# Rescheduled prologue, adjacency and x prefetch on the sync queue, and a split layernorm tail across Vector, GpSimd and Scalar in a raw-semaphore relational graph layer

A Trainium2 kernel in raw Bass, reviewed for correctness before it was run.

## The reference

~~~python
import numpy as np
import jax
import jax.numpy as jnp
def _softmax(x, axis=-1):
    return jax.nn.softmax(x, axis=axis)
def _gelu(x):
    return jax.nn.gelu(x, approximate=True)
def _silu(x):
    return jax.nn.silu(x)
def _sigmoid(x):
    return jax.nn.sigmoid(x)
def _layernorm(x, axis=-1, eps=1e-05):
    m = jnp.mean(x, axis=axis, keepdims=True)
    v = jnp.var(x, axis=axis, keepdims=True)
    return (x - m) / jnp.sqrt(v + eps)
def _scatter_add(tgt, idx, src, axis=0):
    return tgt.at[idx].add(src)
def _segment_sum(src, seg, n):
    return jax.ops.segment_sum(src, seg, n)
kernel_name = 'mk_adj_resnorm_d1_adj_r2_f619af'
def setup_inputs(seed: int=0):
    np.random.seed(seed)
    _w = jnp.asarray
    def _rec_inputs():
        import jax
        import jax.numpy as jnp
        _gk = jax.random.key(seed)
        x = -0.0002928 + 1 * jax.random.normal(jax.random.fold_in(_gk, 1), (8, 1024, 128), jnp.float32)
        _w = (1.0 + jnp.arange(1024, dtype=jnp.float32)) ** (-0.5)
        _w = _w / _w.mean()
        _pij = jnp.clip(0.015625 * _w[:, None] * _w[None, :], 0.0, 1.0)
        _a = jax.random.uniform(jax.random.fold_in(_gk, 2), (8, 1024, 1024)) < _pij
        adj = _a.astype(jnp.int32)
        return (x, adj)
    x, adj = _rec_inputs()
    def _L0_gnn_setup():
        import jax, jax.numpy as jnp
        import numpy as np
        B, N, D_IN, D_OUT, R = (8, 1024, 128, 128, 4)
        key = jax.random.key(seed)
        k1, k2, k3, k4 = jax.random.split(key, 4)
        x = jax.random.normal(k1, (B, N, D_IN), dtype=jnp.float32)
        adj = jnp.zeros((1,), dtype=jnp.float32)
        relation = jax.random.randint(k2, (B, N, N), 0, R + 1, dtype=jnp.int32)
        weight = jax.random.normal(k3, (R, D_IN, D_OUT), dtype=jnp.float32) * 0.05
        bias = jax.random.normal(k4, (D_OUT,), dtype=jnp.float32) * 0.05
        return {'x': x, 'adj': adj, 'relation': relation, 'weight': weight, 'bias': bias}
    _L0_gnn_all = _L0_gnn_setup()
    _L0_gnn_in = {k: v for k, v in _L0_gnn_all.items() if k in ('adj', 'weight', 'bias')}
    del _L0_gnn_all
    return {'x': x, 'adj': adj, 'L0_gnn_adj': _L0_gnn_in['adj'], 'L0_gnn_weight': _L0_gnn_in['weight'], 'L0_gnn_bias': _L0_gnn_in['bias']}
def reference(x, adj, L0_gnn_adj, L0_gnn_weight, L0_gnn_bias):
    import jax
    import jax.numpy as jnp
    def _L0_gnn_ref(x, adj, relation, weight, bias):
        import jax, jax.numpy as jnp
        import numpy as np
        B, N, D_IN, D_OUT, R = (8, 1024, 128, 128, 4)
        rel_ids = jnp.arange(1, weight.shape[0] + 1, dtype=relation.dtype)
        masks = (relation[None] == rel_ids[:, None, None, None]).astype(x.dtype)
        h = jnp.einsum('rbnm,bmd->rbnd', masks, x)
        y = jnp.einsum('rbnd,rdo->bno', h, weight)
        return y + bias
    x = _layernorm(x + _L0_gnn_ref(x, L0_gnn_adj, adj, L0_gnn_weight, L0_gnn_bias), axis=-1)
    return x
_drawn_inputs = setup_inputs
def setup_inputs(seed=0):
    import zlib
    import numpy as np
    out = dict(_drawn_inputs(seed))
    spreads = {}
    factors = {}
    for name, (base, spread) in spreads.items():
        noise = np.random.default_rng([zlib.crc32(name.encode()), seed]).standard_normal(out[name].shape)
        drawn = base * np.exp(spread * noise) if base else spread * noise
        out[name] = jnp.asarray(drawn.astype(out[name].dtype))
    for name, factor in factors.items():
        out[name] = (out[name] * factor).astype(out[name].dtype)
    return out
~~~

## The kernel before

This version passed the check below.

~~~python
import concourse.bass as bass
from concourse import mybir
from contextlib import ExitStack
Q = 4
LANES = 32
WORD = 4
CH = 4
PARTS = 3
ONE_BITS = 0x38
OTHER_BITS = 0xFFFFFFFF ^ (ONE_BITS * 0x01010101)
def relational_layer(nc, x, adj, weight, bias, out):
    fp32, bf16, fp8 = mybir.dt.float32, mybir.dt.bfloat16, mybir.dt.float8e4
    i32, u32 = mybir.dt.int32, mybir.dt.uint32
    ALU, ACT, AX = mybir.AluOpType, mybir.ActivationFunctionType, mybir.AxisListType
    B, N, D = x.shape
    R = weight.shape[0]
    P = Q * LANES
    MQ = N // Q
    J = MQ // (WORD * LANES)
    TILES = J * WORD
    ROWS = N // CH
    G = ROWS // LANES
    CHUNKS = CH * B
    NADJ = 2 * CH
    LEAD = NADJ - 2
    NMASK = 4
    NBANK = 4
    BANK = 512
    EPS = 1e-5
    FINISH_AFTER = 1
    PROJECT_AFTER = 1
    x_p = x.rearrange("b (p t) d -> b p (t d)", p=P)
    out_p = out.rearrange("b (p t) d -> b p (t d)", p=P)
    adj_q = adj.rearrange("b (c g i) (q m) -> b c q i g m", c=CH, i=LANES, q=Q)
    ctx = ExitStack()
    with ctx:
        def sb(name, shape, dt):
            return ctx.enter_context(nc.sbuf_tensor(name, shape, dt))
        def pb(name, shape, dt):
            return ctx.enter_context(nc.psum_tensor(name, shape, dt))
        def sem(name):
            return ctx.enter_context(nc.semaphore(name))
        adj_sb = sb("adj_sb", [P, NADJ, G, MQ], i32)
        mask = sb("mask", [P, NMASK, G, MQ], fp8)
        maskT = sb("maskT", [P, NMASK, G, J, LANES, WORD], fp8)
        x_sb = sb("x_sb", [P, 2, TILES, D], fp32)
        x_rest = sb("x_rest", [P, TILES, D], fp32)
        x_part = sb("x_part", [P, 2, PARTS, TILES, D], bf16)
        x_bias = sb("x_bias", [P, 2, TILES, D], fp32)
        h_sb = sb("h_sb", [P, 2, TILES, P], fp32)
        h_all = sb("h_all", [P, R, TILES, P], fp32)
        w_sb = sb("w_sb", [P, R, D], fp32)
        bias_sb = sb("bias_sb", [P, D], fp32)
        total = sb("total", [P, 2, TILES, D], fp32)
        stats = sb("stats", [P, 2, TILES, 6], fp32)
        small = sb("small", [P, 7, TILES], fp32)
        power = sb("power", [P, TILES], fp32)
        scale = sb("scale", [P, 2, TILES], fp32)
        shift = sb("shift", [P, 2, TILES], fp32)
        out_sb = sb("out_sb", [P, B, TILES, D], fp32)
        seen = sb("seen", [P, G * MQ // WORD], u32)
        above = sb("above", [P, 2], fp32)
        scratch = sb("scratch", [P, 1], fp32)
        ones = sb("ones", [P, 1], fp32)
        act_warm = sb("act_warm", [P, 1], fp32)
        flag = sb("flag", [1, 1], i32)
        h_ps = pb("h_ps", [P, NBANK, BANK], fp32)
        y_ps = pb("y_ps", [P, 2, TILES, D], fp32)
        weights_loaded = sem("weights_loaded")
        bias_loaded = sem("bias_loaded")
        const_set = sem("const_set")
        x_loaded = [sem(f"x_loaded{s}") for s in range(2)]
        adj_loaded = [sem(f"adj_loaded{s}") for s in range(NADJ)]
        masked = sem("masked")
        collected = sem("collected")
        transposed = sem("transposed")
        coarse = sem("coarse")
        rest_made = sem("rest_made")
        middle = sem("middle")
        x_split = sem("x_split")
        biased = sem("biased")
        multiplied = sem("multiplied")
        h_copied = sem("h_copied")
        projected = sem("projected")
        added = sem("added")
        measured = sem("measured")
        scaled = sem("scaled")
        scale_step = sem("scale_step")
        normed = sem("normed")
        stored = sem("stored")
        flag_step = sem("flag_step")
        flag_counted = sem("flag_counted")
        flag_ready = sem("flag_ready")
        g_loaded = sem("g_loaded")
        g_coarse = sem("g_coarse")
        g_rest_made = sem("g_rest_made")
        g_middle = sem("g_middle")
        g_split = sem("g_split")
        g_masked = sem("g_masked")
        g_transposed = sem("g_transposed")
        g_multiplied = sem("g_multiplied")
        g_h_copied = sem("g_h_copied")
        g_projected = sem("g_projected")
        g_added = sem("g_added")
        g_measured = sem("g_measured")
        g_scaled = sem("g_scaled")
        g_scale_step = sem("g_scale_step")
        g_normed = sem("g_normed")
        g_stored = sem("g_stored")
        ALL = slice(0, TILES)
        HALF = [slice(0, TILES // 2), slice(TILES // 2, TILES)]
        def flat(tiles):
            return tiles.rearrange("p t d -> p (t d)")
        def load_adj(eng, b, ch, slot, quadrants, done):
            for q in quadrants:
                eng.dma_start(adj_sb[q * LANES:(q + 1) * LANES, slot], adj_q[b, ch, q]).then_inc(done, 16)
        def load_x(eng, b, slot, done):
            eng.dma_start(flat(x_sb[:, slot]), x_p[b]).then_inc(done, 16)
        def store(eng, b, place, tiles, done):
            eng.dma_start(out_p[b][:, tiles.start * D:tiles.stop * D], flat(out_sb[:, place, tiles])).then_inc(done, 16)
        def round_coarse(slot, done):
            nc.vector.tensor_copy(flat(x_part[:, slot, 0]), flat(x_sb[:, slot])).then_inc(done, 1)
        def take_rest(slot, done):
            nc.gpsimd.tensor_tensor(flat(x_rest), flat(x_sb[:, slot]), flat(x_part[:, slot, 0]),
                                    ALU.subtract).then_inc(done, 1)
        def round_middle(slot, done):
            nc.vector.tensor_copy(flat(x_part[:, slot, 1]), flat(x_rest)).then_inc(done, 1)
        def take_fine(slot, done):
            nc.gpsimd.tensor_tensor(flat(x_part[:, slot, 2]), flat(x_rest), flat(x_part[:, slot, 1]),
                                    ALU.subtract).then_inc(done, 1)
        def add_bias(slot, done):
            nc.gpsimd.tensor_tensor(x_bias[:, slot], x_sb[:, slot],
                                    bias_sb[:, :].unsqueeze(1).to_broadcast([P, TILES, D]), ALU.add).then_inc(done, 1)
        def row_scales(pool, slot, tiles, step, base, done):
            st = stats[:, slot, tiles]
            m0, m1, s0, s1 = st[:, :, 1], st[:, :, 4], st[:, :, 2], st[:, :, 5]
            mean2, diff, devs, diff_sq, within_4, var_4, half_scale = (small[:, n, tiles] for n in range(7))
            nc.gpsimd.tensor_tensor(mean2, m0, m1, ALU.add)
            nc.gpsimd.tensor_tensor(diff, m0, m1, ALU.subtract)
            nc.gpsimd.tensor_tensor(devs, s0, s1, ALU.add).then_inc(step, 1)
            pool.wait_ge(step, base + 1)
            nc.gpsimd.tensor_tensor(diff_sq, diff, diff, ALU.mult)
            nc.gpsimd.tensor_scalar(within_4, devs, 4.0 / D, 4.0 * EPS, ALU.mult, ALU.add).then_inc(step, 1)
            pool.wait_ge(step, base + 2)
            nc.gpsimd.tensor_tensor(var_4, diff_sq, within_4, ALU.add).then_inc(step, 1)
            pool.wait_ge(step, base + 3)
            nc.gpsimd.tensor_tensor(half_scale, var_4, power[:, tiles], ALU.pow)
            nc.gpsimd.tensor_scalar(mean2, mean2, -1.0, 0.0, ALU.mult, ALU.add).then_inc(step, 1)
            pool.wait_ge(step, base + 4)
            nc.gpsimd.tensor_tensor(scale[:, slot, tiles], half_scale, half_scale, ALU.add)
            nc.gpsimd.tensor_tensor(shift[:, slot, tiles], mean2, half_scale, ALU.mult).then_inc(done, 1)
        def add_and_measure(dve, slot, tiles, add_done, add_count, stat_done):
            nc.vector.tensor_tensor(total[:, slot, tiles], y_ps[:, slot, tiles], x_bias[:, slot, tiles],
                                    ALU.add).then_inc(add_done, 1)
            dve.wait_ge(add_done, add_count)
            for t in range(tiles.start, tiles.stop):
                last = nc.vector.bn_stats(stats[:, slot, t, :], total[:, slot, t, :])
            last.then_inc(stat_done, 1)
        def normalize(b, slot, tiles, done):
            for t in range(tiles.start, tiles.stop):
                last = nc.vector.tensor_scalar(out_sb[:, b, t, :], total[:, slot, t, :], scale[:, slot, t:t + 1],
                                               shift[:, slot, t:t + 1], ALU.mult, ALU.add)
            last.then_inc(done, 1)
        def words(values):
            return values.rearrange("p g m -> p (g m)").bitcast(u32)
        def transpose_blocks(slot, done):
            blocks = words(mask[:, slot]).rearrange("p (g k j) -> p g j k", k=LANES, j=J)
            nc.vector.transpose(maskT[:, slot].rearrange("p g j i e -> p (g j i e)").bitcast(u32), blocks).then_inc(done, 1)
        def neighbour_products(mask_slot, bank, slot, done):
            h = h_ps[:, bank, 0:ROWS]
            nc.tensor.matmul(h[:, 0:1], x_part[:, slot, 0, 0, :], x_part[:, slot, 0, 0, 0:1], start=True, stop=True)
            for t in range(TILES):
                for part in range(PARTS):
                    step = t * PARTS + part
                    last = nc.tensor.matmul(h, x_part[:, slot, part, t, :], maskT[:, mask_slot, :, t // WORD, :, t % WORD],
                                            start=(step == 0), stop=(step == TILES * PARTS - 1))
            last.then_inc(done, 1)
        def copy_chunk(h, ch, bank, done):
            places = slice(ch * P // CH, (ch + 1) * P // CH)
            nc.scalar.copy(h[:, :, places].rearrange("d t p -> d p t"),
                           h_ps[:, bank, 0:ROWS].rearrange("d (p t) -> d p t", t=TILES)).then_inc(done, 1)
        def project(h_of, slot, relations, tiles, done):
            for t in range(tiles.start, tiles.stop):
                for r in range(relations):
                    last = nc.tensor.matmul(y_ps[:, slot, t, :], h_of(r)[:, t], w_sb[:, r, :],
                                            start=(r == 0), stop=(r == relations - 1))
            last.then_inc(done, 1)
        def over_batches(eng, step):
            def pair(u):
                for slot in range(2):
                    step(u, slot)
            pair(0)
            with eng.Fori(1, B // 2 - 1) as u:
                pair(u)
            pair(B // 2 - 1)
        def reached(n, least):
            return n >= least if type(n) is int else True
        def within(n, end):
            return n < end if type(n) is int else True
        def load_ahead(eng, u, slot, ch, quadrants):
            b = 2 * u + slot
            c = CH * b + ch
            if not within(c + LEAD, CHUNKS):
                return
            if reached(c, 2):
                eng.wait_ge(masked, c - 1)
            ahead = ch + LEAD
            place = (CH * slot + ahead) % NADJ
            load_adj(eng, b + ahead // CH, ahead % CH, place, quadrants, adj_loaded[place])
        block = ctx.enter_context(nc.Block())
        @block.sync
        def _(sp):
            load_x(sp, 0, 0, x_loaded[0])
            for c in range(LEAD):
                load_adj(sp, c // CH, c % CH, c, (0, 1) if c < 2 else range(Q), adj_loaded[c])
                if c == 0:
                    sp.dma_start(bias_sb[:, :], bias.unsqueeze(0).to_broadcast([P, D])).then_inc(bias_loaded, 16)
                if c == 1:
                    load_x(sp, 1, 1, x_loaded[1])
                if c == 2:
                    sp.dma_start(w_sb[:, :, :], weight.rearrange("r d o -> d r o")).then_inc(weights_loaded, 16)
            def step(u, slot):
                b = 2 * u + slot
                for ch in range(CH):
                    load_ahead(sp, u, slot, ch, (0, 1))
                if within(b + 2, B):
                    sp.wait_ge(rest_made, b + 1)
                    sp.wait_ge(biased, b + 1)
                    load_x(sp, b + 2, slot, x_loaded[slot])
            over_batches(sp, step)
            for b in range(B - 1):
                sp.wait_ge(normed, b + 1)
                store(sp, b, b, ALL, stored)
            for half in range(2):
                sp.wait_ge(normed, B + half)
                store(sp, B - 1, B - 1, HALF[half], stored)
            sp.wait_ge(stored, 16 * (B + 1))
            sp.wait_ge(flag_ready, 1)
            again = sp.value_load(flag[0:1, 0:1], min_val=0, max_val=P)
            with sp.If(again > 0):
                sp.sem_inc(g_stored, 16)
                with sp.Fori(0, B) as b:
                    sp.wait_ge(g_stored, 16 * (b + 1))
                    load_x(sp, b, 0, g_loaded)
                    for ch in range(CH):
                        load_adj(sp, b, ch, ch, range(Q), g_loaded)
                    sp.wait_ge(g_normed, b + 1)
                    store(sp, b, 0, ALL, g_stored)
                sp.wait_ge(g_stored, 16 * (B + 1))
            sp.end_ifs()
        @block.gpsimd
        def _(pool):
            nc.gpsimd.memset(power[:, :], -0.5)
            nc.gpsimd.memset(ones[:, :], 1.0).then_inc(const_set, 1)
            pool.wait_ge(const_set, 1)
            def rest(b, slot):
                pool.wait_ge(coarse, b + 1)
                if reached(b, 1):
                    pool.wait_ge(x_split, b)
                take_rest(slot, rest_made)
            def fine(b, slot):
                pool.wait_ge(middle, b + 1)
                take_fine(slot, x_split)
                if reached(b, 2):
                    pool.wait_ge(added, b - 1)
                add_bias(slot, biased)
            def scales(b, slot, tiles=ALL, half=0):
                pool.wait_ge(measured, b + half + 1)
                if reached(b, 2):
                    pool.wait_ge(normed, b - 1)
                row_scales(pool, slot, tiles, scale_step, 4 * (b + half), scaled)
            def step(u, slot):
                b = 2 * u + slot
                if within(b + 1, B):
                    rest(b + 1, 1 - slot)
                    fine(b + 1, 1 - slot)
                if reached(b, 1):
                    scales(b - 1, 1 - slot)
            rest(0, 0)
            pool.wait_ge(bias_loaded, 16)
            fine(0, 0)
            over_batches(pool, step)
            for half in range(2):
                scales(B - 1, 1, HALF[half], half)
            pool.wait_ge(flag_ready, 1)
            again = pool.value_load(flag[0:1, 0:1], min_val=0, max_val=P)
            with pool.If(again > 0):
                with pool.Fori(0, B) as b:
                    pool.wait_ge(g_coarse, b + 1)
                    take_rest(0, g_rest_made)
                    add_bias(0, g_split)
                    pool.wait_ge(g_middle, b + 1)
                    take_fine(0, g_split)
                    pool.wait_ge(g_measured, b + 1)
                    row_scales(pool, 0, ALL, g_scale_step, 4 * b, g_scaled)
            pool.end_ifs()
        @block.scalar
        def _(act):
            for c in range(2):
                load_adj(act, c // CH, c % CH, c, (2, 3), adj_loaded[c])
            act.wait_ge(const_set, 1)
            nc.scalar.copy(act_warm[:, :], ones[:, :])
            def copy_h(b, slot, ch):
                act.wait_ge(multiplied, CH * b + ch + 1)
                if reached(b, 2):
                    act.wait_ge(projected, 2 * (b - 1))
                copy_chunk(h_sb[:, slot], ch, ch % NBANK, h_copied)
            def step(u, slot):
                b = 2 * u + slot
                for ch in range(CH):
                    c = CH * b + ch
                    place = CH * slot + ch
                    act.wait_ge(adj_loaded[place], 16 * Q * (u + 1))
                    if reached(c, NMASK):
                        act.wait_ge(transposed, c - NMASK + 1)
                        act.wait_ge(collected, c - NMASK + 2)
                    load_ahead(act, u, slot, ch, (2, 3))
                    nc.scalar.activation(mask[:, ch % NMASK].rearrange("p g m -> p (g m)"),
                                         adj_sb[:, place].rearrange("p g m -> p (g m)"), ACT.Copy,
                                         saturate=False).then_inc(masked, 1)
                    if ch >= 2:
                        copy_h(b, slot, ch - 2)
                    elif reached(b, 1):
                        copy_h(b - 1, 1 - slot, CH + ch - 2)
            over_batches(act, step)
            for ch in (CH - 2, CH - 1):
                copy_h(B - 1, 1, ch)
            act.wait_ge(flag_ready, 1)
            again = act.value_load(flag[0:1, 0:1], min_val=0, max_val=P)
            with act.If(again > 0):
                with act.Fori(0, B) as b:
                    with act.Fori(0, R) as r:
                        for ch in range(CH):
                            act.wait_ge(g_multiplied, CH * R * b + CH * r + ch + 1)
                            copy_chunk(h_all[:, r], ch, ch % NBANK, g_h_copied)
            act.end_ifs()
        @block.vector
        def _(dve):
            nc.vector.memset(seen[:, :], 0).then_inc(collected, 1)
            def coarse_part(b, slot, u):
                dve.wait_ge(x_loaded[slot], 16 * (u + 1))
                if reached(b, 2):
                    dve.wait_ge(multiplied, CH * (b - 1))
                round_coarse(slot, coarse)
            def middle_part(b, slot):
                dve.wait_ge(rest_made, b + 1)
                round_middle(slot, middle)
            def measure(b, slot, tiles=ALL, half=0):
                dve.wait_ge(projected, 2 * b + (half + 1 if tiles is not ALL else 2))
                dve.wait_ge(biased, b + 1)
                if reached(b, 2):
                    dve.wait_ge(normed, b - 1)
                    dve.wait_ge(scaled, b - 1)
                add_and_measure(dve, slot, tiles, added, b + half + 1, measured)
            def finish(b, slot, tiles=ALL, half=0):
                dve.wait_ge(scaled, b + half + 1)
                normalize(b, slot, tiles, normed)
            def step(u, slot):
                b = 2 * u + slot
                for ch in range(CH):
                    c = CH * b + ch
                    dve.wait_ge(masked, c + 1)
                    if reached(c, NMASK):
                        dve.wait_ge(multiplied, c - NMASK + 1)
                    transpose_blocks(ch % NMASK, transposed)
                    dve.wait_ge(collected, c + 1)
                    nc.vector.tensor_tensor(seen[:, :], seen[:, :], words(mask[:, ch % NMASK]),
                                            ALU.bitwise_or).then_inc(collected, 1)
                    if ch == 0 and within(b + 1, B):
                        coarse_part(b + 1, 1 - slot, u + slot)
                    if ch == 2 and within(b + 1, B):
                        middle_part(b + 1, 1 - slot)
                    if ch == FINISH_AFTER and reached(b, 2):
                        finish(b - 2, slot)
                    if ch == 3 and reached(b, 1):
                        measure(b - 1, 1 - slot)
            coarse_part(0, 0, 0)
            middle_part(0, 0)
            over_batches(dve, step)
            finish(B - 2, 0)
            dve.wait_ge(collected, CHUNKS + 1)
            nc.vector.tensor_scalar(seen[:, :], seen[:, :], OTHER_BITS, None, ALU.bitwise_and).then_inc(flag_step, 1)
            dve.wait_ge(flag_step, 1)
            nc.vector.reduce_max(above[:, 0:1], seen[:, :], AX.X).then_inc(flag_step, 1)
            dve.wait_ge(flag_step, 2)
            nc.vector.tensor_scalar(above[:, 1:2], above[:, 0:1], 0.0, None, ALU.is_gt).then_inc(flag_step, 1)
            for half in range(2):
                measure(B - 1, 1, HALF[half], half)
            for half in range(2):
                finish(B - 1, 1, HALF[half], half)
            dve.wait_ge(flag_counted, 1)
            nc.vector.tensor_copy(flag[:, :], h_ps[0:1, 0, 0:1]).then_inc(flag_ready, 1)
            dve.wait_ge(flag_ready, 1)
            again = dve.value_load(flag[0:1, 0:1], min_val=0, max_val=P)
            with dve.If(again > 0):
                with dve.Fori(0, B) as b:
                    dve.wait_ge(g_loaded, 16 * (1 + Q * CH) * (b + 1))
                    round_coarse(0, g_coarse)
                    dve.wait_ge(g_rest_made, b + 1)
                    round_middle(0, g_middle)
                    for r in range(R):
                        for ch in range(CH):
                            k = CH * R * b + CH * r + ch
                            slot = ch % NMASK
                            if r > 0:
                                dve.wait_ge(g_transposed, k - NMASK + 1)
                                nc.vector.memset(scratch[:, :], 0.0)
                            nc.vector.tensor_scalar(mask[:, slot].rearrange("p g m -> p (g m)"),
                                                    adj_sb[:, ch].rearrange("p g m -> p (g m)"),
                                                    float(r + 1), None, ALU.is_equal, saturate=False).then_inc(g_masked, 1)
                            dve.wait_ge(g_masked, k + 1)
                            if r > 0:
                                dve.wait_ge(g_multiplied, k - NMASK + 1)
                            transpose_blocks(slot, g_transposed)
                    dve.wait_ge(g_projected, b + 1)
                    dve.wait_ge(g_split, 2 * (b + 1))
                    add_and_measure(dve, 0, ALL, g_added, b + 1, g_measured)
                    dve.wait_ge(g_scaled, b + 1)
                    normalize(0, 0, ALL, g_normed)
            dve.end_ifs()
        @block.tensor
        def _(pe):
            def finish(b, slot):
                pe.wait_ge(h_copied, CH * (b + 1))
                if reached(b, 2):
                    pe.wait_ge(added, b - 1)
                for half in range(2):
                    project(lambda r: h_sb[:, slot], slot, 1, HALF[half], projected)
            def step(u, slot):
                b = 2 * u + slot
                for ch in range(CH):
                    c = CH * b + ch
                    pe.wait_ge(x_split, b + 1)
                    pe.wait_ge(transposed, c + 1)
                    if reached(c, NBANK):
                        pe.wait_ge(h_copied, c - NBANK + 1)
                    neighbour_products(ch % NMASK, ch % NBANK, slot, multiplied)
                    if ch == PROJECT_AFTER and reached(b, 1):
                        finish(b - 1, 1 - slot)
            pe.wait_ge(weights_loaded, 16)
            over_batches(pe, step)
            finish(B - 1, 1)
            pe.wait_ge(flag_step, 3)
            nc.tensor.matmul(h_ps[0:1, 0, 0:1], above[:, 1:2], ones[:, 0:1], start=True, stop=True).then_inc(flag_counted, 1)
            pe.wait_ge(flag_ready, 1)
            again = pe.value_load(flag[0:1, 0:1], min_val=0, max_val=P)
            with pe.If(again > 0):
                with pe.Fori(0, B) as b:
                    with pe.Fori(0, R) as r:
                        for ch in range(CH):
                            pe.wait_ge(g_split, 2 * (b + 1))
                            pe.wait_ge(g_transposed, CH * R * b + CH * r + ch + 1)
                            neighbour_products(ch % NMASK, ch % NBANK, 0, g_multiplied)
                            pe.wait_ge(g_h_copied, CH * R * b + CH * r + ch + 1)
                            pe.wait_ge(flag_ready, 1)
                    project(lambda r: h_all[:, r], 0, R, ALL, g_projected)
            pe.end_ifs()
_INS = ['x', 'adj', 'L0_gnn_weight', 'L0_gnn_bias']
def kernel(**inputs):
    import numpy as _np
    import concourse.bacc as _bacc
    from concourse import mybir as _mybir
    from concourse.bass_utils import run_bass_kernel_spmd as _run
    nc = _bacc.Bacc("TRN2", target_bir_lowering=False, num_devices=1)
    arrays, args = {}, []
    for name in _INS:
        a = _np.ascontiguousarray(inputs[name])
        arrays[f"in_{name}_dram"] = a
        args.append(nc.dram_tensor(f"in_{name}_dram", a.shape, _mybir.dt.from_np(a.dtype), kind="ExternalInput").ap())
    x = inputs['x']
    out = nc.dram_tensor("out_0_dram", x.shape, _mybir.dt.from_np(_np.dtype(x.dtype)), kind="ExternalOutput").ap()
    relational_layer(nc, *args, out)
    r = _run(nc, [arrays], core_ids=[0])
    return r.results[0]["out_0_dram"]
~~~

## The change

The change shortens the start and end of the pipeline. The two subtracts of batch 0's three-way bf16 split move from GpSimd to the Vector engine. The sync queue issues nearly all adjacency loads, with eight chunks up front, and weights are awaited only at the first projection. For the last batch, `bn_aggr` replaces most of the GpSimd statistics chain, and Scalar normalizes the first half while Vector normalizes the second. Small Scalar copies take the place of the prefetch DMAs that Scalar used to issue.

~~~diff
--- before.py
+++ after.py
@@ -54,16 +54,19 @@
         total = sb("total", [P, 2, TILES, D], fp32)
         stats = sb("stats", [P, 2, TILES, 6], fp32)
         small = sb("small", [P, 7, TILES], fp32)
         power = sb("power", [P, TILES], fp32)
+        mean_var = sb("mean_var", [P, TILES, 2], fp32)
+        minus_mean = sb("minus_mean", [P, TILES], fp32)
+        last_var = sb("last_var", [P, TILES], fp32)
         scale = sb("scale", [P, 2, TILES], fp32)
         shift = sb("shift", [P, 2, TILES], fp32)
         out_sb = sb("out_sb", [P, B, TILES, D], fp32)
         seen = sb("seen", [P, G * MQ // WORD], u32)
         above = sb("above", [P, 2], fp32)
         scratch = sb("scratch", [P, 1], fp32)
         ones = sb("ones", [P, 1], fp32)
-        act_warm = sb("act_warm", [P, 1], fp32)
+        act_filled = sb("act_filled", [P, NMASK], fp32)
         flag = sb("flag", [1, 1], i32)
         h_ps = pb("h_ps", [P, NBANK, BANK], fp32)
         y_ps = pb("y_ps", [P, 2, TILES, D], fp32)
         weights_loaded = sem("weights_loaded")
@@ -86,8 +89,12 @@
         measured = sem("measured")
         scaled = sem("scaled")
         scale_step = sem("scale_step")
         normed = sem("normed")
+        aggregated = sem("aggregated")
+        last_var_ready = sem("last_var_ready")
+        last_scale_ready = sem("last_scale_ready")
+        half_normed = sem("half_normed")
         stored = sem("stored")
         flag_step = sem("flag_step")
         flag_counted = sem("flag_counted")
         flag_ready = sem("flag_ready")
@@ -119,23 +126,23 @@
         def store(eng, b, place, tiles, done):
             eng.dma_start(out_p[b][:, tiles.start * D:tiles.stop * D], flat(out_sb[:, place, tiles])).then_inc(done, 16)
         def round_coarse(slot, done):
             nc.vector.tensor_copy(flat(x_part[:, slot, 0]), flat(x_sb[:, slot])).then_inc(done, 1)
-        def take_rest(slot, done):
-            nc.gpsimd.tensor_tensor(flat(x_rest), flat(x_sb[:, slot]), flat(x_part[:, slot, 0]),
+        def take_rest(eng, slot, done):
+            eng.tensor_tensor(flat(x_rest), flat(x_sb[:, slot]), flat(x_part[:, slot, 0]),
                                     ALU.subtract).then_inc(done, 1)
         def round_middle(slot, done):
             nc.vector.tensor_copy(flat(x_part[:, slot, 1]), flat(x_rest)).then_inc(done, 1)
-        def take_fine(slot, done):
-            nc.gpsimd.tensor_tensor(flat(x_part[:, slot, 2]), flat(x_rest), flat(x_part[:, slot, 1]),
+        def take_fine(eng, slot, done):
+            eng.tensor_tensor(flat(x_part[:, slot, 2]), flat(x_rest), flat(x_part[:, slot, 1]),
                                     ALU.subtract).then_inc(done, 1)
         def add_bias(slot, done):
             nc.gpsimd.tensor_tensor(x_bias[:, slot], x_sb[:, slot],
                                     bias_sb[:, :].unsqueeze(1).to_broadcast([P, TILES, D]), ALU.add).then_inc(done, 1)
-        def row_scales(pool, slot, tiles, step, base, done):
-            st = stats[:, slot, tiles]
+        def row_scales(pool, slot, step, base, done):
+            st = stats[:, slot]
             m0, m1, s0, s1 = st[:, :, 1], st[:, :, 4], st[:, :, 2], st[:, :, 5]
-            mean2, diff, devs, diff_sq, within_4, var_4, half_scale = (small[:, n, tiles] for n in range(7))
+            mean2, diff, devs, diff_sq, within_4, var_4, half_scale = (small[:, n, :] for n in range(7))
             nc.gpsimd.tensor_tensor(mean2, m0, m1, ALU.add)
             nc.gpsimd.tensor_tensor(diff, m0, m1, ALU.subtract)
             nc.gpsimd.tensor_tensor(devs, s0, s1, ALU.add).then_inc(step, 1)
             pool.wait_ge(step, base + 1)
@@ -143,13 +150,26 @@
             nc.gpsimd.tensor_scalar(within_4, devs, 4.0 / D, 4.0 * EPS, ALU.mult, ALU.add).then_inc(step, 1)
             pool.wait_ge(step, base + 2)
             nc.gpsimd.tensor_tensor(var_4, diff_sq, within_4, ALU.add).then_inc(step, 1)
             pool.wait_ge(step, base + 3)
-            nc.gpsimd.tensor_tensor(half_scale, var_4, power[:, tiles], ALU.pow)
+            nc.gpsimd.tensor_tensor(half_scale, var_4, power[:, :], ALU.pow)
             nc.gpsimd.tensor_scalar(mean2, mean2, -1.0, 0.0, ALU.mult, ALU.add).then_inc(step, 1)
             pool.wait_ge(step, base + 4)
-            nc.gpsimd.tensor_tensor(scale[:, slot, tiles], half_scale, half_scale, ALU.add)
-            nc.gpsimd.tensor_tensor(shift[:, slot, tiles], mean2, half_scale, ALU.mult).then_inc(done, 1)
+            nc.gpsimd.tensor_tensor(scale[:, slot, :], half_scale, half_scale, ALU.add)
+            nc.gpsimd.tensor_tensor(shift[:, slot, :], mean2, half_scale, ALU.mult).then_inc(done, 1)
+        def last_variances(dve, tiles, half):
+            dve.wait_ge(measured, B + half)
+            for t in range(tiles.start, tiles.stop):
+                last = nc.vector.bn_aggr(mean_var[:, t, :], stats[:, 1, t, :])
+            last.then_inc(aggregated, 1)
+            dve.wait_ge(aggregated, half + 1)
+            nc.vector.tensor_scalar(minus_mean[:, tiles], mean_var[:, tiles, 0], -1.0, None, ALU.mult)
+            nc.vector.tensor_scalar(last_var[:, tiles], mean_var[:, tiles, 1], EPS, None, ALU.add).then_inc(last_var_ready, 1)
+        def last_scales(pool, tiles, half):
+            pool.wait_ge(last_var_ready, half + 1)
+            nc.gpsimd.tensor_tensor(scale[:, 1, tiles], last_var[:, tiles], power[:, tiles], ALU.pow).then_inc(last_scale_ready, 1)
+            pool.wait_ge(last_scale_ready, half + 1)
+            nc.gpsimd.tensor_tensor(shift[:, 1, tiles], minus_mean[:, tiles], scale[:, 1, tiles], ALU.mult).then_inc(scaled, 1)
         def add_and_measure(dve, slot, tiles, add_done, add_count, stat_done):
             nc.vector.tensor_tensor(total[:, slot, tiles], y_ps[:, slot, tiles], x_bias[:, slot, tiles],
                                     ALU.add).then_inc(add_done, 1)
             dve.wait_ge(add_done, add_count)
@@ -196,45 +216,49 @@
         def reached(n, least):
             return n >= least if type(n) is int else True
         def within(n, end):
             return n < end if type(n) is int else True
-        def load_ahead(eng, u, slot, ch, quadrants):
+        def load_ahead(sp, u, slot, ch):
             b = 2 * u + slot
             c = CH * b + ch
-            if not within(c + LEAD, CHUNKS):
+            if not reached(c, 2) or not within(c + LEAD, CHUNKS):
                 return
-            if reached(c, 2):
-                eng.wait_ge(masked, c - 1)
+            sp.wait_ge(masked, c - 1)
             ahead = ch + LEAD
             place = (CH * slot + ahead) % NADJ
-            load_adj(eng, b + ahead // CH, ahead % CH, place, quadrants, adj_loaded[place])
+            load_adj(sp, b + ahead // CH, ahead % CH, place, range(Q), adj_loaded[place])
         block = ctx.enter_context(nc.Block())
         @block.sync
         def _(sp):
+            def load_x_after(b, slot):
+                sp.wait_ge(rest_made, b + 1)
+                sp.wait_ge(biased, b + 1)
+                load_x(sp, b + 2, slot, x_loaded[slot])
             load_x(sp, 0, 0, x_loaded[0])
-            for c in range(LEAD):
-                load_adj(sp, c // CH, c % CH, c, (0, 1) if c < 2 else range(Q), adj_loaded[c])
-                if c == 0:
+            for c in range(NADJ):
+                if c == LEAD:
+                    load_x_after(0, 0)
+                load_adj(sp, c // CH, c % CH, c, (0, 1) if c == 0 else range(Q), adj_loaded[c])
+                if c == 1:
                     sp.dma_start(bias_sb[:, :], bias.unsqueeze(0).to_broadcast([P, D])).then_inc(bias_loaded, 16)
                 if c == 1:
                     load_x(sp, 1, 1, x_loaded[1])
-                if c == 2:
+                if c == 3:
                     sp.dma_start(w_sb[:, :, :], weight.rearrange("r d o -> d r o")).then_inc(weights_loaded, 16)
             def step(u, slot):
                 b = 2 * u + slot
+                if reached(b, 1) and within(b + 2, B):
+                    load_x_after(b, slot)
                 for ch in range(CH):
-                    load_ahead(sp, u, slot, ch, (0, 1))
-                if within(b + 2, B):
-                    sp.wait_ge(rest_made, b + 1)
-                    sp.wait_ge(biased, b + 1)
-                    load_x(sp, b + 2, slot, x_loaded[slot])
+                    load_ahead(sp, u, slot, ch)
             over_batches(sp, step)
             for b in range(B - 1):
                 sp.wait_ge(normed, b + 1)
                 store(sp, b, b, ALL, stored)
-            for half in range(2):
-                sp.wait_ge(normed, B + half)
-                store(sp, B - 1, B - 1, HALF[half], stored)
+            sp.wait_ge(half_normed, 1)
+            store(sp, B - 1, B - 1, HALF[0], stored)
+            sp.wait_ge(normed, B)
+            store(sp, B - 1, B - 1, HALF[1], stored)
             sp.wait_ge(stored, 16 * (B + 1))
             sp.wait_ge(flag_ready, 1)
             again = sp.value_load(flag[0:1, 0:1], min_val=0, max_val=P)
             with sp.If(again > 0):
@@ -256,51 +280,50 @@
             def rest(b, slot):
                 pool.wait_ge(coarse, b + 1)
                 if reached(b, 1):
                     pool.wait_ge(x_split, b)
-                take_rest(slot, rest_made)
+                take_rest(nc.gpsimd, slot, rest_made)
             def fine(b, slot):
                 pool.wait_ge(middle, b + 1)
-                take_fine(slot, x_split)
+                take_fine(nc.gpsimd, slot, x_split)
                 if reached(b, 2):
                     pool.wait_ge(added, b - 1)
                 add_bias(slot, biased)
-            def scales(b, slot, tiles=ALL, half=0):
-                pool.wait_ge(measured, b + half + 1)
+            def scales(b, slot):
+                pool.wait_ge(measured, b + 1)
                 if reached(b, 2):
                     pool.wait_ge(normed, b - 1)
-                row_scales(pool, slot, tiles, scale_step, 4 * (b + half), scaled)
+                row_scales(pool, slot, scale_step, 4 * b, scaled)
             def step(u, slot):
                 b = 2 * u + slot
                 if within(b + 1, B):
                     rest(b + 1, 1 - slot)
                     fine(b + 1, 1 - slot)
                 if reached(b, 1):
                     scales(b - 1, 1 - slot)
-            rest(0, 0)
+            pool.wait_ge(x_loaded[0], 16)
             pool.wait_ge(bias_loaded, 16)
-            fine(0, 0)
+            add_bias(0, biased)
             over_batches(pool, step)
             for half in range(2):
-                scales(B - 1, 1, HALF[half], half)
+                last_scales(pool, HALF[half], half)
             pool.wait_ge(flag_ready, 1)
             again = pool.value_load(flag[0:1, 0:1], min_val=0, max_val=P)
             with pool.If(again > 0):
                 with pool.Fori(0, B) as b:
                     pool.wait_ge(g_coarse, b + 1)
-                    take_rest(0, g_rest_made)
+                    take_rest(nc.gpsimd, 0, g_rest_made)
                     add_bias(0, g_split)
                     pool.wait_ge(g_middle, b + 1)
-                    take_fine(0, g_split)
+                    take_fine(nc.gpsimd, 0, g_split)
                     pool.wait_ge(g_measured, b + 1)
-                    row_scales(pool, 0, ALL, g_scale_step, 4 * b, g_scaled)
+                    row_scales(pool, 0, g_scale_step, 4 * b, g_scaled)
             pool.end_ifs()
         @block.scalar
         def _(act):
-            for c in range(2):
-                load_adj(act, c // CH, c % CH, c, (2, 3), adj_loaded[c])
+            load_adj(act, 0, 0, 0, (2, 3), adj_loaded[0])
             act.wait_ge(const_set, 1)
-            nc.scalar.copy(act_warm[:, :], ones[:, :])
+            nc.scalar.copy(act_filled[:, 0:1], ones[:, :])
             def copy_h(b, slot, ch):
                 act.wait_ge(multiplied, CH * b + ch + 1)
                 if reached(b, 2):
                     act.wait_ge(projected, 2 * (b - 1))
@@ -313,9 +336,10 @@
                     act.wait_ge(adj_loaded[place], 16 * Q * (u + 1))
                     if reached(c, NMASK):
                         act.wait_ge(transposed, c - NMASK + 1)
                         act.wait_ge(collected, c - NMASK + 2)
-                    load_ahead(act, u, slot, ch, (2, 3))
+                    if reached(c, 1):
+                        nc.scalar.copy(act_filled[:, ch:ch + 1], ones[:, :])
                     nc.scalar.activation(mask[:, ch % NMASK].rearrange("p g m -> p (g m)"),
                                          adj_sb[:, place].rearrange("p g m -> p (g m)"), ACT.Copy,
                                          saturate=False).then_inc(masked, 1)
                     if ch >= 2:
@@ -324,8 +348,13 @@
                         copy_h(b - 1, 1 - slot, CH + ch - 2)
             over_batches(act, step)
             for ch in (CH - 2, CH - 1):
                 copy_h(B - 1, 1, ch)
+            act.wait_ge(scaled, B)
+            for t in range(TILES // 2):
+                last = nc.scalar.activation(out_sb[:, B - 1, t, :], total[:, 1, t, :], ACT.Identity,
+                                            bias=shift[:, 1, t:t + 1], scale=scale[:, 1, t:t + 1])
+            last.then_inc(half_normed, 1)
             act.wait_ge(flag_ready, 1)
             again = act.value_load(flag[0:1, 0:1], min_val=0, max_val=P)
             with act.If(again > 0):
                 with act.Fori(0, B) as b:
@@ -351,11 +380,11 @@
                 if reached(b, 2):
                     dve.wait_ge(normed, b - 1)
                     dve.wait_ge(scaled, b - 1)
                 add_and_measure(dve, slot, tiles, added, b + half + 1, measured)
-            def finish(b, slot, tiles=ALL, half=0):
-                dve.wait_ge(scaled, b + half + 1)
-                normalize(b, slot, tiles, normed)
+            def finish(b, slot):
+                dve.wait_ge(scaled, b + 1)
+                normalize(b, slot, ALL, normed)
             def step(u, slot):
                 b = 2 * u + slot
                 for ch in range(CH):
                     c = CH * b + ch
@@ -365,18 +394,22 @@
                     transpose_blocks(ch % NMASK, transposed)
                     dve.wait_ge(collected, c + 1)
                     nc.vector.tensor_tensor(seen[:, :], seen[:, :], words(mask[:, ch % NMASK]),
                                             ALU.bitwise_or).then_inc(collected, 1)
-                    if ch == 0 and within(b + 1, B):
+                    if ch == 1 and within(b + 1, B):
                         coarse_part(b + 1, 1 - slot, u + slot)
                     if ch == 2 and within(b + 1, B):
                         middle_part(b + 1, 1 - slot)
                     if ch == FINISH_AFTER and reached(b, 2):
                         finish(b - 2, slot)
                     if ch == 3 and reached(b, 1):
                         measure(b - 1, 1 - slot)
             coarse_part(0, 0, 0)
+            dve.wait_ge(coarse, 1)
+            take_rest(nc.vector, 0, rest_made)
             middle_part(0, 0)
+            dve.wait_ge(middle, 1)
+            take_fine(nc.vector, 0, x_split)
             over_batches(dve, step)
             finish(B - 2, 0)
             dve.wait_ge(collected, CHUNKS + 1)
             nc.vector.tensor_scalar(seen[:, :], seen[:, :], OTHER_BITS, None, ALU.bitwise_and).then_inc(flag_step, 1)
@@ -385,10 +418,11 @@
             dve.wait_ge(flag_step, 2)
             nc.vector.tensor_scalar(above[:, 1:2], above[:, 0:1], 0.0, None, ALU.is_gt).then_inc(flag_step, 1)
             for half in range(2):
                 measure(B - 1, 1, HALF[half], half)
-            for half in range(2):
-                finish(B - 1, 1, HALF[half], half)
+                last_variances(dve, HALF[half], half)
+            dve.wait_ge(scaled, B + 1)
+            normalize(B - 1, 1, HALF[1], normed)
             dve.wait_ge(flag_counted, 1)
             nc.vector.tensor_copy(flag[:, :], h_ps[0:1, 0, 0:1]).then_inc(flag_ready, 1)
             dve.wait_ge(flag_ready, 1)
             again = dve.value_load(flag[0:1, 0:1], min_val=0, max_val=P)
@@ -423,8 +457,10 @@
             def finish(b, slot):
                 pe.wait_ge(h_copied, CH * (b + 1))
                 if reached(b, 2):
                     pe.wait_ge(added, b - 1)
+                if not reached(b, 1):
+                    pe.wait_ge(weights_loaded, 16)
                 for half in range(2):
                     project(lambda r: h_sb[:, slot], slot, 1, HALF[half], projected)
             def step(u, slot):
                 b = 2 * u + slot
@@ -436,9 +472,8 @@
                         pe.wait_ge(h_copied, c - NBANK + 1)
                     neighbour_products(ch % NMASK, ch % NBANK, slot, multiplied)
                     if ch == PROJECT_AFTER and reached(b, 1):
                         finish(b - 1, 1 - slot)
-            pe.wait_ge(weights_loaded, 16)
             over_batches(pe, step)
             finish(B - 1, 1)
             pe.wait_ge(flag_step, 3)
             nc.tensor.matmul(h_ps[0:1, 0, 0:1], above[:, 1:2], ones[:, 0:1], start=True, stop=True).then_inc(flag_counted, 1)
~~~

## The check

The check is the build for the chip, then a run in the instruction-level simulator with its race detector on. The run must end, and the outputs must be finite and agree with the reference within bounds. The ways it can end:

A. it passes
B. a data race: two accesses to the same memory (SBUF, PSUM or DRAM) that nothing orders, a PSUM bank conflict among them
C. a semaphore race: a wait that different increments can meet, or an increment or clear that is not ordered with a wait and can change what the wait sees
D. deadlock or hang: instructions wait on each other for ever, whether the build finds the cycle, the simulator stops, or the run times out
E. NaN or inf turns up in an output or on the way
F. wrong values: finite, but they differ from the reference by more than the check allows
G. a read of memory that was never written or still holds another tile's data, or an access out of bounds
H. the build refuses the kernel: no space, an operand or instruction that the hardware rules do not allow, or a check of the builder such as low-precision accumulation
I. the chip stops the program with an error

## The review, before the run

**Semaphores now incremented by two engines.** `rest_made` and `x_split` get their first increment from Vector and the later ones from GpSimd.
- GpSimd's first increments come in `rest(1,1)` and `fine(1,1)`. `rest` waits `x_split >= 1` before its subtract.
- Vector issues `take_fine(nc.vector, 0, x_split)` only after `rest_made >= 1` and `middle >= 1`.
- Both sequences are therefore totally ordered, and no wait can be met by the wrong increment. The same `x_split` wait protects `x_rest` between the two engines.

**x buffers.** The early `load_x_after(0, 0)` overwrites `x_sb[:, 0]`.
- Its readers are `round_coarse` and `take_rest` (covered by `rest_made >= 1`, since Vector waits `coarse >= 1` first) and `add_bias` (`biased >= 1`).
- GpSimd's new `x_loaded[0] >= 16` wait precedes `biased`, so batch 2's increments on that semaphore come after it.
- Batches 0 and 1 load directly, batch 2 in the prologue, and batches 3..7 from steps 1..5. That gives four loads per slot, matching the `16 * (u + 1)` waits.

**Adjacency.**
- Chunk 0 is split between the sync and Scalar queues, 32 + 32 = 64. Every other chunk gets 64 from sync.
- Chunks 6 and 7 move to the prologue, and `load_ahead` now returns for `c < 2`, so nothing is loaded twice.
- Chunk `c+6` reuses the place of chunk `c-2`, and `masked >= c-1` covers that conversion. At c=25 the last load is chunk 31.

**Deadlock.**
- Sync blocks before chunk 6 on `biased >= 1`, which needs only x 0 and the bias. Both are issued earlier.
- At step b, sync needs `biased >= b+1`. That needs Vector's `measure(b-2)` in step b-1, hence chunk 4b-1. Sync has already issued through 4b+5.
- Vector's `coarse_part(b+1)` at `ch == 1` waits `multiplied >= 4b`. The Tensor engine needs transposes already made, the copy of chunk 4b-5, and earlier `x_split`, `added` and `weights_loaded` signals for that.
- `middle_part(b+1)` at `ch == 2` follows it in program order, so GpSimd can supply `rest_made`.

**x_part reuse.** `multiplied >= 4b` covers batch b-1, the previous user of the slot. Moving the call from chunk 0 to chunk 1 only makes the overwrite later.

**Last batch counts.**
- `measured` is 7 after the loop, then 8 and 9, matching `B + half`.
- `scaled` is 7, then 8 and 9. Scalar waits 8 and Vector waits 9.
- `normed` ends at 8, matching `sp.wait_ge(normed, B)`. `half_normed` covers the other half.
- `stored` is 7 + 2 DMAs, which is 144.

**Last batch hazards.**
- `last_scales` drops the explicit `normed` wait. However, `last_var_ready` comes from Vector after `measure(7)` waited `normed >= 6` and `scaled >= 6`, so slot 1's scale, shift and stats are free.
- Scalar reads `total[:, 1, 0:4]` and writes `out_sb` tiles 0..3, while Vector uses tiles 4..7.
- The Vector RAW hops wait on `measured` and `aggregated`. The GpSimd hop waits on `last_scale_ready`.

**Filler copies.** Column `ch` of `act_filled` is rewritten four chunks later. Before that, Scalar waits `transposed >= c-3`, which follows the `masked` increment after the earlier copy. The prologue write of column 0 is ordered before c=4 in the same way. `ones` is covered by `const_set`.

**PSUM and weights.** Each half of `y_ps` is exactly one bank, with `projected >= 15` and `16` as before. Batch 0's `finish` waits `weights_loaded` before the first read of `w_sb`.

**Numerics and operands.**
- `row_scales` treats stats 1/4 as means and 2/5 as summed squared deviations. `bn_aggr` should turn these into mean and variance.
- `(var + EPS)^-0.5` and `-mean * scale` are the right affine terms.
- The Trainium skill's "ScalarE: Activation LUTs" page allows `[128,1]` pointer scale and bias, so `ACT.Identity` fits.
- Vector's fp32-minus-bf16 subtracts are the same operations as before on another engine. Shapes `[P,4]` and `[P,2]` agree, and the added SBUF is a few hundred bytes at most.

The place that deserves least trust is the new tail: `bn_aggr` on a flat six-element row, and the three-engine handoff through `scaled`. Its counts close.

A 89%, B 3%, C 2%, D 2%, E 0.5%, F 1.5%, G 0.5%, H 1%, I 0.5%

Forecast: A

## The result

The version passed the check.

## Why

The run shows one pass for the whole changed version. No run with a part left out is shown, so the reasons below come from the code. The slips named are not run.

**Two engines on `rest_made` and `x_split`.** Vector makes the first increment of each with `take_rest(nc.vector, 0, rest_made)` and `take_fine(nc.vector, 0, x_split)`. GpSimd's first subtract is for batch 1, and `rest` runs `pool.wait_ge(x_split, b)` with b = 1 before it. That wait needs Vector's fine step, which follows `rest_made` and `middle`. The two engines' increments therefore have a fixed order. The same wait keeps GpSimd from overwriting `x_rest` while Vector still reads it.

**The split itself on Vector.** Each dependent hop has a wait: `dve.wait_ge(coarse, 1)`, the `rest_made` wait inside `middle_part`, and `dve.wait_ge(middle, 1)`. Without one of them, a Vector instruction would read its predecessor's output on program order alone. The Trainium skill's "VectorE: DVE Perf Modes" page reports stale reads in that situation.

**GpSimd's first read of x.** `rest(0, 0)` used to wait for `coarse`, which implied that x had landed. With that call gone, `pool.wait_ge(x_loaded[0], 16)` takes its place. It orders `add_bias(0, biased)` behind the load of `x_sb`. The next load into that slot waits for `biased >= 1`, so the count of 16 cannot come from a later DMA.

**Adjacency prefetch.** The prologue now loads chunks 0 to 7, and `load_ahead` returns when `not reached(c, 2)`. Chunk 8 is the first loaded later, at c = 2, into place 0 after `masked >= 1`. Without that guard, and with the `masked` wait skipped for c < 2 as before, chunks 6 and 7 would be loaded twice. Their semaphores would reach 128 early and satisfy the waits meant for chunks 14 and 15.

**Progress of the sync queue.** Before chunk 6 it waits for `rest_made >= 1` and `biased >= 1`. Both depend only on x of batch 0 and the bias, which are issued earlier. At step b >= 2 the `biased` wait reaches back to `measure(b-2)` after chunk 4b-1, while sync has already issued chunks through 4b+5.

**The tail.** `scaled` is 7 after the loop and becomes 8 and 9 from the two `last_scales` calls. Scalar waits for 8 with `act.wait_ge(scaled, B)`, and Vector waits for 9. A Scalar wait for 7 would have let it read slot 1's old scales. `normed` ends at 8, so a sync wait for 9, which the earlier version used, would have hung. `sp.wait_ge(half_normed, 1)` covers the half that Scalar writes.

**Reuse in the tail.** `last_scales` has no `normed` wait of its own. It runs after `last_var_ready`, and Vector signals that only after `measure(B - 1, ...)` has waited for `normed >= 6` and `scaled >= 6`. Slot 1's scale, shift and stats are free by then.

**Weights.** Only `project` reads `w_sb` in the main path. The wait now sits in `finish` for batch 0, before the first such read.

**What is not settled.** The drawn adjacency holds only 0 and 1, so by the code the `again > 0` branches are not taken, and the edited calls there are not run with data. The margin of the comparison and the gain in time are not shown.

## On a chip

The pass leaves open how much time the new schedule saves and how closely the chip's GpSimd `pow`, `bn_aggr` and Scalar `ACT.Identity` match the simulated values; nothing shown measures either. Several signals, such as `last_var_ready` on the second of two `tensor_scalar` instructions, also cover earlier unsignalled work of the same engine. The skill's "PSUM — Partial Sum Buffer" page calls the Scalar and Vector queues strict FIFO. That speaks for the order of the instructions but does not state that the earlier writes have landed when the later signal fires, and no chip run is shown.

## The review in hindsight

The forecast was right. What decided it was counting the semaphores to their final values, especially in "Last batch counts", where `scaled` at 7, 8 and 9 and `normed` at 8 were set against the waits of the tail. The review also looked for the guard that the new `last_scales` lacks, and found it in the waits inside `measure(7)`. The deadlock argument compared the chunks that sync has issued with the chunk it depends on, rather than resting on the larger prefetch.

There is a small gap. It did not say that the `minus_mean` write and all but the last `bn_aggr` of each half carry no increment and depend on the engine finishing in order. It also did not note that the changed calls inside the `again > 0` branches are not reached with 0/1 adjacency.

## What to carry to other kernels

When work moves to another engine, list the waits that its old position implied and check that each has a replacement, as the new `x_loaded[0]` wait does for the dropped `coarse` wait. When two engines increment one semaphore, and a wait does not need all of their increments that can have landed by then, find the wait that puts one engine's increments before the other's. When a prologue loads more, check that the loop starts that much later, and recount every final value that a tail wait compares with. On Vector, a dependent pair of instructions still needs a wait or an explicit drain between them.
